# Vector-engine degree and scale computation between the layer 0 row groups and the GRU layers, with its cross-engine semaphores

A Trainium2 kernel in raw Bass, reviewed for correctness before it was run.

## The reference

~~~python
import numpy as np
import jax
import jax.numpy as jnp
def _softmax(x, axis=-1):
    return jax.nn.softmax(x, axis=axis)
def _gelu(x):
    return jax.nn.gelu(x, approximate=True)
def _silu(x):
    return jax.nn.silu(x)
def _sigmoid(x):
    return jax.nn.sigmoid(x)
def _layernorm(x, axis=-1, eps=1e-05):
    m = jnp.mean(x, axis=axis, keepdims=True)
    v = jnp.var(x, axis=axis, keepdims=True)
    return (x - m) / jnp.sqrt(v + eps)
def _scatter_add(tgt, idx, src, axis=0):
    return tgt.at[idx].add(src)
def _segment_sum(src, seg, n):
    return jax.ops.segment_sum(src, seg, n)
kernel_name = 'mk_adj_resnorm_d4_adj_r2_82d9f9'
def setup_inputs(seed: int=0):
    np.random.seed(seed)
    _w = jnp.asarray
    def _rec_inputs():
        import jax
        import jax.numpy as jnp
        _gk = jax.random.key(seed)
        x = -9.806e-05 + 1 * jax.random.normal(jax.random.fold_in(_gk, 1), (4096, 64), jnp.float32)
        _w = (1.0 + jnp.arange(4096, dtype=jnp.float32)) ** (-0.5)
        _w = _w / _w.mean()
        _pij = jnp.clip(0.000488281 * _w[:, None] * _w[None, :], 0.0, 1.0)
        _a = jax.random.uniform(jax.random.fold_in(_gk, 2), (4096, 4096)) < _pij
        _af = _a.astype(jnp.float32)
        adj = _af
        return (x, adj)
    x, adj = _rec_inputs()
    def _L0_gnn_setup():
        import jax, jax.numpy as jnp
        import numpy as np
        N, D_IN, D_OUT = (4096, 64, 64)
        MAX_NEIGH = 100
        DECAY = 0.5
        key = jax.random.key(seed)
        k1, k2, k3, k4 = jax.random.split(key, 4)
        stdv = 1.0 / np.sqrt(D_OUT)
        inputs = {'input': jax.random.normal(k1, (N, D_IN), dtype=jnp.float32), 'adj': jax.random.randint(k2, (N, N), 0, 2).astype(jnp.float32), 'weight': jax.random.uniform(k3, (D_IN, D_OUT), minval=-stdv, maxval=stdv, dtype=jnp.float32), 'bias': jax.random.uniform(k4, (D_OUT,), minval=-stdv, maxval=stdv, dtype=jnp.float32)}
        return inputs
    _L0_gnn_all = _L0_gnn_setup()
    _L0_gnn_in = {k: v for k, v in _L0_gnn_all.items() if k in ('weight', 'bias')}
    del _L0_gnn_all
    def _L1_gnn_setup():
        import jax, jax.numpy as jnp
        import numpy as np
        N, D = (6144, 64)
        def _ggc(x, adj, W, wih, whh, bih, bhh):
            m = adj @ (x @ W)
            gi = m @ wih.T + bih
            gh = x @ whh.T + bhh
            i_r, i_z, i_n = jnp.split(gi, 3, axis=-1)
            h_r, h_z, h_n = jnp.split(gh, 3, axis=-1)
            r = jax.nn.sigmoid(i_r + h_r)
            z = jax.nn.sigmoid(i_z + h_z)
            n = jnp.tanh(i_n + r * h_n)
            return (1.0 - z) * n + z * x
        key = jax.random.key(seed)
        ks = jax.random.split(key, 8)
        s = 1.0 / np.sqrt(D)
        return {'x': jax.random.normal(ks[0], (N, D), jnp.float32), 'adj': jax.random.uniform(ks[1], (N, N), jnp.float32), 'W1': jax.random.normal(ks[2], (D, D), jnp.float32) * s, 'wih1': jax.random.normal(ks[3], (3 * D, D), jnp.float32) * s, 'whh1': jax.random.normal(ks[4], (3 * D, D), jnp.float32) * s, 'bih1': jnp.zeros((3 * D,), jnp.float32), 'bhh1': jnp.zeros((3 * D,), jnp.float32), 'W2': jax.random.normal(ks[5], (D, D), jnp.float32) * s, 'wih2': jax.random.normal(ks[6], (3 * D, D), jnp.float32) * s, 'whh2': jax.random.normal(ks[7], (3 * D, D), jnp.float32) * s, 'bih2': jnp.zeros((3 * D,), jnp.float32), 'bhh2': jnp.zeros((3 * D,), jnp.float32)}
    _L1_gnn_all = _L1_gnn_setup()
    _L1_gnn_in = {k: v for k, v in _L1_gnn_all.items() if k in ('W1', 'wih1', 'whh1', 'bih1', 'bhh1', 'W2', 'wih2', 'whh2', 'bih2', 'bhh2')}
    del _L1_gnn_all
    def _L2_gnn_setup():
        import jax, jax.numpy as jnp
        import numpy as np
        N = 8192
        IN_C = 64
        OUT_C = 64
        key = jax.random.key(seed)
        k1, k2, k3 = jax.random.split(key, 3)
        g_data = jax.random.normal(k1, (N, IN_C), dtype=jnp.float32)
        g_adj = jax.random.uniform(k2, (N, N), dtype=jnp.float32)
        bound = 1.44 * np.sqrt(6.0 / (IN_C + OUT_C))
        W = jax.random.uniform(k3, (IN_C, OUT_C), dtype=jnp.float32, minval=-bound, maxval=bound)
        return {'g_data': g_data, 'g_adj': g_adj, 'W': W}
    _L2_gnn_all = _L2_gnn_setup()
    _L2_gnn_in = {k: v for k, v in _L2_gnn_all.items() if k in ('W',)}
    del _L2_gnn_all
    def _L3_gnn_setup():
        import jax, jax.numpy as jnp
        import numpy as np
        N = 8192
        F_IN = 64
        F_OUT = 64
        key = jax.random.key(seed)
        k1, k2, k3 = jax.random.split(key, 3)
        features = jax.random.normal(k1, (N, F_IN), dtype=jnp.float32)
        adj = jax.random.uniform(k2, (N, N), dtype=jnp.float32)
        W = jax.random.normal(k3, (F_OUT, 2 * F_IN), dtype=jnp.float32)
        return {'features': features, 'adj': adj, 'W': W}
    _L3_gnn_all = _L3_gnn_setup()
    _L3_gnn_in = {k: v for k, v in _L3_gnn_all.items() if k in ('W',)}
    del _L3_gnn_all
    return {'x': x, 'adj': adj, 'L0_gnn_weight': _L0_gnn_in['weight'], 'L0_gnn_bias': _L0_gnn_in['bias'], 'L1_gnn_W1': _L1_gnn_in['W1'], 'L1_gnn_wih1': _L1_gnn_in['wih1'], 'L1_gnn_whh1': _L1_gnn_in['whh1'], 'L1_gnn_bih1': _L1_gnn_in['bih1'], 'L1_gnn_bhh1': _L1_gnn_in['bhh1'], 'L1_gnn_W2': _L1_gnn_in['W2'], 'L1_gnn_wih2': _L1_gnn_in['wih2'], 'L1_gnn_whh2': _L1_gnn_in['whh2'], 'L1_gnn_bih2': _L1_gnn_in['bih2'], 'L1_gnn_bhh2': _L1_gnn_in['bhh2'], 'L2_gnn_W': _L2_gnn_in['W'], 'L3_gnn_W': _L3_gnn_in['W']}
def reference(x, adj, L0_gnn_weight, L0_gnn_bias, L1_gnn_W1, L1_gnn_wih1, L1_gnn_whh1, L1_gnn_bih1, L1_gnn_bhh1, L1_gnn_W2, L1_gnn_wih2, L1_gnn_whh2, L1_gnn_bih2, L1_gnn_bhh2, L2_gnn_W, L3_gnn_W):
    import jax
    import jax.numpy as jnp
    def _L0_gnn_ref(input, adj, weight, bias):
        import jax, jax.numpy as jnp
        import numpy as np
        N, D_IN, D_OUT = (4096, 64, 64)
        MAX_NEIGH = 100
        DECAY = 0.5
        support = input @ weight
        mask = (adj != 0).astype(support.dtype)
        rank = jnp.cumsum(mask, axis=1)
        deg = rank[:, -1:]
        k = jnp.minimum(deg, float(MAX_NEIGH))
        pos = rank - (deg - k)
        w = mask * jnp.where(pos > 0, DECAY ** (k - pos), 0.0)
        out = w @ support + bias
        return out
    def _L1_gnn_ref(x, adj, W1, wih1, whh1, bih1, bhh1, W2, wih2, whh2, bih2, bhh2):
        import jax, jax.numpy as jnp
        import numpy as np
        N, D = (6144, 64)
        def _ggc(x, adj, W, wih, whh, bih, bhh):
            m = adj @ (x @ W)
            gi = m @ wih.T + bih
            gh = x @ whh.T + bhh
            i_r, i_z, i_n = jnp.split(gi, 3, axis=-1)
            h_r, h_z, h_n = jnp.split(gh, 3, axis=-1)
            r = jax.nn.sigmoid(i_r + h_r)
            z = jax.nn.sigmoid(i_z + h_z)
            n = jnp.tanh(i_n + r * h_n)
            return (1.0 - z) * n + z * x
        h = jax.nn.relu(_ggc(x, adj, W1, wih1, whh1, bih1, bhh1))
        return jax.nn.relu(_ggc(h, adj, W2, wih2, whh2, bih2, bhh2))
    def _L2_gnn_ref(g_data, g_adj, W):
        import jax, jax.numpy as jnp
        import numpy as np
        N = 8192
        IN_C = 64
        OUT_C = 64
        n = g_adj.shape[0]
        a = g_adj + jnp.eye(n, dtype=g_adj.dtype)
        deg = a.sum(axis=1)
        dinv = jnp.where(deg > 0, deg ** (-0.5), 0.0)
        a_norm = dinv[:, None] * a * dinv[None, :]
        out = a_norm @ g_data
        out = out @ W
        return out
    def _L3_gnn_ref(features, adj, W):
        import jax, jax.numpy as jnp
        import numpy as np
        N = 8192
        F_IN = 64
        F_OUT = 64
        neigh = jnp.matmul(adj, features)
        deg = jnp.sum(adj, axis=1, keepdims=True) + 1.0
        neigh = neigh / deg
        data = jnp.concatenate([features, neigh], axis=-1)
        return jnp.matmul(data, W.T)
    x = _layernorm(x + _L0_gnn_ref(x, adj, L0_gnn_weight, L0_gnn_bias), axis=-1)
    x = _layernorm(x + _L1_gnn_ref(x, adj, L1_gnn_W1, L1_gnn_wih1, L1_gnn_whh1, L1_gnn_bih1, L1_gnn_bhh1, L1_gnn_W2, L1_gnn_wih2, L1_gnn_whh2, L1_gnn_bih2, L1_gnn_bhh2), axis=-1)
    x = _layernorm(x + _L2_gnn_ref(x, adj, L2_gnn_W), axis=-1)
    x = _layernorm(x + _L3_gnn_ref(x, adj, L3_gnn_W), axis=-1)
    return x
_drawn_inputs = setup_inputs
def setup_inputs(seed=0):
    import zlib
    import numpy as np
    out = dict(_drawn_inputs(seed))
    spreads = {'L1_gnn_bih1': (0.0, 0.445),
     'L1_gnn_bhh1': (0.0, 0.8),
     'L1_gnn_bih2': (0.0, 0.1),
     'L1_gnn_bhh2': (0.0, 0.468)}
    factors = {}
    for name, (base, spread) in spreads.items():
        noise = np.random.default_rng([zlib.crc32(name.encode()), seed]).standard_normal(out[name].shape)
        drawn = base * np.exp(spread * noise) if base else spread * noise
        out[name] = jnp.asarray(drawn.astype(out[name].dtype))
    for name, factor in factors.items():
        out[name] = (out[name] * factor).astype(out[name].dtype)
    return out
~~~

## The kernel before

This version passed the check below.

~~~python
from contextlib import ExitStack
import concourse.bass as bass
from concourse import mybir
N, D = 4096, 64
P = 128
JB = N // P
GC = 512
G = N // GC
B = GC // P
Q = G // 2
JP = JB // 2
NLOAD = 16
MAX_NEIGH = 100
STEP = 128
KEEP = 127 * STEP
CUT = KEEP - MAX_NEIGH * STEP
SCALE = 256.0
EPS = 1e-5
LAYERS = 5
EARLY = JB - 2 * GC // P
ALU = mybir.AluOpType
ACT = mybir.ActivationFunctionType
AX = mybir.AxisListType.X
F32, F16, BF16 = mybir.dt.float32, mybir.dt.float16, mybir.dt.bfloat16
FP8, I16 = mybir.dt.float8e4, mybir.dt.int16
def build(nc, a):
    with ExitStack() as ctx:
        def sb(name, shape, dt=F32):
            return ctx.enter_context(nc.sbuf_tensor(name, shape, dt))
        def ps(name, shape):
            return ctx.enter_context(nc.psum_tensor(name, shape, F32))
        def sem(name):
            return ctx.enter_context(nc.semaphore(name))
        adjT = sb("adjT", [P, Q, JB, 2 * GC], FP8)
        xm = sb("xm", [P, N])
        xrow = sb("xrow", [P, JB, D])
        hrow = sb("hrow", [P, JB, D])
        S = [sb(f"S{i}", [P, JB, 2 * D], F16) for i in range(2)]
        wgt = sb("wgt", [P, 2, 2, GC], I16)
        yT = sb("yT", [P, 2, GC])
        rz = sb("rz", [P, B, 2 * D])
        nn = sb("nn", [P, B, D])
        t1 = sb("t1", [P, B, D])
        t2 = sb("t2", [P, B, D])
        ts = sb("ts", [P, B, D])
        z = sb("z", [P, B, D])
        zc = sb("zc", [P, B, D])
        sq = sb("sq", [P, B, D])
        stat = sb("stat", [P, 3, 2 * B])
        rstd = sb("rstd", [P, 2 * B])
        mhalf = sb("mhalf", [P, JB])
        ones = sb("ones", [P, GC], BF16)
        cutw = sb("cutw", [P, P], BF16)
        degsum = sb("degsum", [P, JB])
        deg1 = sb("deg1", [P, JB])
        rdeg = sb("rdeg", [P, JB])
        scaleb = sb("scaleb", [P, B])
        dinv = sb("dinv", [P, JB])
        dinvS = sb("dinvS", [P, JB])
        consts = sb("consts", [P, 3 * P + D])
        tri = sb("tri", [P, P], BF16)
        fix = sb("fix", [P, P], BF16)
        eye8 = sb("eye8", [P, P], FP8)
        w_y = sb("w_y", [P, 2 * D])
        w_s = sb("w_s", [D, 3 * D])
        w_g = sb("w_g", [P, 2, 4 * D])
        brow = rz[0:2, :, :].rearrange("p b d -> p (b d)").rearrange("p (l c) -> p l c", l=2)
        b16 = sb("b16", [34, 2, 4 * D], F16)
        w_a = sb("w_a", [D, D])
        bias0 = sb("bias0", [P, D])
        identity = consts[:, 2 * P:3 * P]
        merge0 = consts[:, 3 * P:3 * P + D]
        V = [ps(f"V{c}", [P, GC]) for c in range(2)]
        Y = [ps(f"Y{c}", [P, GC]) for c in range(2)]
        gates = ps("gates", [P, B, 4 * D])
        turn = ps("turn", [P, GC])
        sup = ps("sup", [P, B, 2 * D])
        rowsum = [gates[:, 2 * c, :].rearrange("p (b d) -> p b d", d=D) for c in range(2)]
        wide = [hrow[:, 2 * B * i:2 * B * (i + 1), :] for i in range(3)]
        picked = [rz[:, :, :], hrow[:, 6 * B:8 * B, :].rearrange("p b d -> p (b d)").rearrange("p (b c) -> p b c", c=P)]
        load = [sem(f"load{i}") for i in range(NLOAD)]
        small_in = sem("small_in")
        gate_zero = sem("gate_zero")
        gate_in = sem("gate_in")
        gate_const = sem("gate_const")
        xT_in = [sem(f"xT_in{g}") for g in range(G)]
        ws_in = sem("ws_in")
        consts_in = sem("consts_in")
        const_ready = sem("const_ready")
        bias_added = sem("bias_added")
        v_done = [sem(f"v_done{c}") for c in range(2)]
        w_ready = [sem(f"w_ready{c}") for c in range(2)]
        v_total = [sem(f"v_total{c}") for c in range(2)]
        deg_picked = [sem(f"deg_picked{c}") for c in range(2)]
        deg_in = sem("deg_in")
        deg_step = sem("deg_step")
        dinv_pow = sem("dinv_pow")
        dinv_ready = sem("dinv_ready")
        y_done = sem("y_done")
        y_half = sem("y_half")
        y0_out = [sem(f"y0_out{c}") for c in range(2)]
        y_out = sem("y_out")
        combined = sem("combined")
        sums_read = sem("sums_read")
        rz_ready = sem("rz_ready")
        n_in = sem("n_in")
        n_ready = sem("n_ready")
        chain = sem("chain")
        var_ready = sem("var_ready")
        rstd_ready = sem("rstd_ready")
        rows0_ready = sem("rows0_ready")
        rows_ready = sem("rows_ready")
        turned = sem("turned")
        xT_ready = sem("xT_ready")
        sup_done = sem("sup_done")
        hi_ready = sem("hi_ready")
        t_ready = sem("t_ready")
        s_ready = sem("s_ready")
        stored = sem("stored")
        def adj_tile(q, jb, c):
            return adjT[:, q, jb, c * GC:(c + 1) * GC]
        TURNS = {0: 0, 1: G, 3: 2 * G}
        SUPS = {-1: 0, 0: G, 1: 2 * G}
        SPLITS = {-1: 0, 0: G, 1: 2 * G, 2: 3 * G, 3: 4 * G}
        CONSTS = 9
        block = ctx.enter_context(nc.Block())
        @block.sync
        def _(sp):
            for i, name in enumerate(("w0", "W1", "W2")):
                sp.dma_start(w_s[:, i * D:(i + 1) * D], a[name]).then_inc(ws_in, 16)
            for g in range(G - 1, -1, -1):
                sp.dma_start(xm[0:D, g * GC:(g + 1) * GC], a["xT"][:, g * GC:(g + 1) * GC]).then_inc(xT_in[g], 16)
            sp.dma_start(xrow[:, :, :], a["xrow"]).then_inc(small_in, 16)
            sp.dma_start(bias0[:, :], a["bias"].to_broadcast([P, D])).then_inc(small_in, 16)
            for half in range(2):
                rows = slice(half * D, (half + 1) * D)
                sp.dma_start(w_y[rows, 0:D], a["L2W"]).then_inc(small_in, 16)
                sp.dma_start(w_y[rows, D:2 * D], a["L3WT"][D:2 * D, :]).then_inc(small_in, 16)
            sp.dma_start(w_a[:, :], a["L3WT"][0:D, :]).then_inc(small_in, 16)
            sp.wait_ge(gate_zero, 3)
            for l in range(2):
                for src, b, rows, at in (("whh", "bhh", slice(0, D), 3 * D), ("wih", "bih", slice(D, P), 2 * D)):
                    w, row = a[f"{src}{l + 1}T"], 1 if b == "bhh" else 0
                    sp.dma_start(w_g[rows, l, 0:2 * D], w[:, 0:2 * D]).then_inc(gate_in, 16)
                    sp.dma_start(w_g[rows, l, at:at + D], w[:, 2 * D:3 * D]).then_inc(gate_in, 16)
                    sp.dma_start(brow[row:row + 1, l, 0:2 * D], a[f"{b}{l + 1}"][:, 0:2 * D]).then_inc(gate_in, 16)
                    sp.dma_start(brow[row:row + 1, l, at:at + D], a[f"{b}{l + 1}"][:, 2 * D:3 * D]).then_inc(gate_in, 16)
            for g in range(G):
                sp.wait_ge(rows_ready, 3 * G + g + 1)
                sp.dma_start(a["out"][g], xrow[:, g * B:(g + 1) * B, :]).then_inc(stored, 16)
            sp.wait_ge(stored, 16 * G)
        @block.gpsimd
        def _(pool):
            def root(n, blocks):
                pool.wait_ge(var_ready, n + 1)
                nc.gpsimd.tensor_tensor(rstd[:, 0:blocks], stat[:, 2, 0:blocks], mhalf[:, 0:blocks], ALU.pow)\
                    .then_inc(rstd_ready, 1)
            def split_rows(layer, g):
                blk = slice(g * B, (g + 1) * B)
                pool.wait_ge(rows_ready, (layer - 1) * G + g + 1)
                scale = dinvS[:, blk] if layer == 2 else scaleb[:, 0:B]
                nc.gpsimd.tensor_tensor(ts[:, :, :], xrow[:, blk, :], scale[:, :, None].to_broadcast([P, B, D]), ALU.mult)\
                    .then_inc(t_ready, 1)
                pool.wait_ge(hi_ready, SPLITS[layer] + g + 1)
                s = S[(layer + 1) % 2][:, blk, :]
                nc.gpsimd.tensor_tensor(s[:, :, D:2 * D], ts[:, :, :], s[:, :, 0:D], ALU.subtract).then_inc(s_ready, 1)
            for q in range(Q):
                for n in range(JP):
                    i = q * JP + n
                    if i >= NLOAD:
                        pool.wait_ge(load[i % NLOAD], 16 * (i // NLOAD))
                    jp = JP - 1 - n
                    pool.dma_start(adjT[:, q, 2 * jp:2 * jp + 2, :], a["adjT"][q, jp]).then_inc(load[i % NLOAD], 16)
                    if i == 6:
                        pool.wait_ge(const_ready, CONSTS)
                        pool.wait_ge(small_in, 16 * 7)
                        nc.gpsimd.tensor_tensor(xrow[:, :, :], xrow[:, :, :],
                                                bias0[:, None, :].to_broadcast([P, JB, D]), ALU.add).then_inc(bias_added, 1)
                    if q >= 1 and n == 13:
                        root(q - 1, 2 * B)
            root(Q - 1, 2 * B)
            pool.wait_ge(deg_step, 1)
            nc.gpsimd.tensor_tensor(dinv[:, :], deg1[:, :], mhalf[:, :], ALU.pow).then_inc(dinv_pow, 1)
            pool.wait_ge(dinv_ready, 2)
            for layer in (2, 3, 4):
                for g in range(G):
                    root(Q + (layer - 2) * G + g, B)
                    if layer < 4:
                        split_rows(layer, g)
        @block.scalar
        def _(act):
            act.dma_start(consts[:, :], a["consts"]).then_inc(consts_in, 16)
            def take_y(layer, g):
                e = layer * G + g
                act.wait_ge(y_done, e + 1)
                if layer == 0:
                    if g >= 2:
                        act.wait_ge(combined, g - 1)
                    nc.scalar.activation(yT[:, 0, :], Y[0][:, :], ACT.Copy).then_inc(y0_out[0], 1)
                    return
                act.wait_ge(combined, e - 1)
                if layer in (1, 2):
                    nc.scalar.activation(yT[D:P, e % 2, :], Y[e % 2][0:D, :], ACT.Copy).then_inc(y_half, 1)
                else:
                    nc.scalar.activation(yT[:, e % 2, :], Y[e % 2][:, :], ACT.Copy).then_inc(y_out, 1)
            def take_xT(layer, g):
                act.wait_ge(turned, TURNS[layer] + g + 1)
                nc.scalar.activation(xm[0:D, g * GC:(g + 1) * GC], turn[0:D, :], ACT.Copy).then_inc(xT_ready, 1)
            def hi_of_support(layer, g):
                act.wait_ge(sup_done, SUPS[layer] + g + 1)
                nc.scalar.activation(S[(layer + 1) % 2][:, g * B:(g + 1) * B, 0:D], sup[:, :, 0:D], ACT.Copy)\
                    .then_inc(hi_ready, 1)
            def hi_of_rows(layer, g):
                act.wait_ge(t_ready, (layer - 2) * G + g + 1)
                nc.scalar.activation(S[(layer + 1) % 2][:, g * B:(g + 1) * B, 0:D], ts[:, :, :], ACT.Copy)\
                    .then_inc(hi_ready, 1)
            for q in range(Q):
                for t in range(JB):
                    for c in range(2):
                        act.wait_ge(v_done[c], q * JB + t + 1)
                        nc.scalar.activation(wgt[:, c, t % 2, :], V[c][:, :], ACT.Relu).then_inc(w_ready[c], 1)
                take_y(0, 2 * q)
            def gate(layer, g):
                e = layer * G + g
                act.wait_ge(combined, e + 1)
                if e > G:
                    act.wait_ge(rows_ready, e - G)
                nc.scalar.activation(rz[:, :, :], gates[:, :, 0:2 * D], ACT.Sigmoid).then_inc(rz_ready, 1)
                act.wait_ge(n_in, e - G + 1)
                nc.scalar.activation(nn[:, :, :], t2[:, :, :], ACT.Tanh).then_inc(n_ready, 1)
            for layer in range(1, LAYERS):
                take_y(layer, 0)
                take_y(layer, 1)
                for g in range(G):
                    if layer in (1, 2):
                        gate(layer, g)
                    if layer != 1 and 1 <= g < G - 1:
                        take_y(layer, g + 1)
                    if layer == 1:
                        if g >= 1:
                            take_xT(1, g - 1)
                            hi_of_support(1, g - 1)
                        if 1 <= g < G - 1:
                            take_y(layer, g + 1)
                    if layer in (2, 3):
                        hi_of_rows(layer, g)
                    if layer == 3:
                        take_xT(3, g)
                if layer == 1:
                    take_xT(1, G - 1)
                    hi_of_support(1, G - 1)
        @block.vector
        def _(dve):
            steps = [0]
            def did(ins):
                steps[0] += 1
                ins.then_inc(chain, 1)
            def after():
                dve.wait_ge(chain, steps[0])
            def norm(n, z, zc, sq, dst, ready):
                blocks = z.shape[1]
                after()
                did(nc.vector.tensor_reduce(stat[:, 0, 0:blocks], z, AX, ALU.add))
                after()
                did(nc.vector.scalar_tensor_tensor(out=zc, in0=stat[:, 0, 0:blocks, None].to_broadcast([P, blocks, D]),
                                                   scalar=-1.0 / D, in1=z, op0=ALU.mult, op1=ALU.add))
                after()
                did(nc.vector.tensor_tensor(sq, zc, zc, ALU.mult))
                after()
                did(nc.vector.tensor_reduce(stat[:, 1, 0:blocks], sq, AX, ALU.add))
                after()
                nc.vector.tensor_scalar(stat[:, 2, 0:blocks], stat[:, 1, 0:blocks], 1.0 / D, EPS, ALU.mult, ALU.add)\
                    .then_inc(var_ready, 1)
                dve.wait_ge(rstd_ready, n + 1)
                nc.vector.tensor_tensor(dst, zc, rstd[:, 0:blocks, None].to_broadcast([P, blocks, D]), ALU.mult)\
                    .then_inc(ready, 1)
            def take_y(layer, g):
                e = layer * G + g
                if layer == 0:
                    dve.wait_ge(y_done, e + 1)
                    if g >= 2:
                        dve.wait_ge(combined, g - 1)
                    nc.vector.tensor_copy(yT[:, 1, :], Y[1][:, :]).then_inc(y0_out[1], 1)
                else:
                    dve.wait_ge(y_half, e - G + 1)
                    nc.vector.tensor_tensor(xm[D:P, g * GC:(g + 1) * GC], Y[e % 2][D:P, :], yT[D:P, e % 2, :], ALU.add)\
                        .then_inc(y_out, 1)
            def take_xT(g):
                dve.wait_ge(turned, g + 1)
                nc.vector.tensor_copy(xm[0:D, g * GC:(g + 1) * GC], turn[0:D, :]).then_inc(xT_ready, 1)
            def rows0(q):
                pair = xrow[:, 2 * q * B:(2 * q + 2) * B, :]
                if q == 0:
                    dve.wait_ge(bias_added, 1)
                dve.wait_ge(combined, 2 * q + 2)
                did(nc.vector.tensor_tensor(wide[0].rearrange("p (c b) d -> p c (b d)", c=2), gates[:, 0:4:2, :],
                                            pair.rearrange("p (c b) d -> p c (b d)", c=2), ALU.add))
                norm(q, wide[0], wide[1], wide[2], pair, rows0_ready)
            def pick_degree(q, c):
                dve.wait_ge(v_total[c], q + 1)
                nc.vector.tensor_tensor(picked[c], V[c][:, :].rearrange("p (b c) -> p b c", c=P),
                                        identity[:, None, :].to_broadcast([P, B, P]), ALU.mult)\
                    .then_inc(deg_picked[c], 1)
            def sum_degree(q):
                for c in range(2):
                    e = 2 * q + c
                    dve.wait_ge(deg_picked[c], q + 1)
                    nc.vector.tensor_reduce(degsum[:, e * B:(e + 1) * B], picked[c], AX, ALU.add).then_inc(deg_in, 1)
            def split_support(layer, g):
                n = SPLITS[layer] + (G - g if layer < 0 else g + 1)
                s = S[(layer + 1) % 2][:, g * B:(g + 1) * B, :]
                if layer <= 0:
                    dve.wait_ge(sup_done, n)
                    nc.vector.tensor_copy(s[:, :, 0:D], sup[:, :, 0:D]).then_inc(hi_ready, 1)
                dve.wait_ge(hi_ready, n)
                nc.vector.tensor_tensor(s[:, :, D:2 * D], sup[:, :, 0:D], s[:, :, 0:D], ALU.subtract)\
                    .then_inc(s_ready, 1)
            def layer0_groups(q):
                rows0(q)
                for g in (2 * q, 2 * q + 1):
                    take_xT(g)
                    split_support(0, g)
            nc.vector.memset(w_g[:, :, :], 0.0).then_inc(gate_zero, 1)
            nc.vector.memset(brow[:, :, :], 0.0).then_inc(gate_zero, 1)
            nc.vector.memset(b16[:, :, :], 0.0).then_inc(gate_zero, 1)
            nc.vector.memset(mhalf[:, :], -0.5).then_inc(const_ready, 1)
            nc.vector.memset(scaleb[:, :], SCALE).then_inc(const_ready, 1)
            nc.vector.memset(cutw[:, :], -float(CUT) / P).then_inc(const_ready, 1)
            nc.vector.memset(ones[:, :], 1.0).then_inc(const_ready, 1)
            dve.wait_ge(ws_in, 16 * 3)
            nc.vector.tensor_scalar(w_s[:, :], w_s[:, :], SCALE, None, ALU.mult).then_inc(const_ready, 1)
            dve.wait_ge(consts_in, 16)
            nc.vector.tensor_copy(tri[:, :], consts[:, 0:P]).then_inc(const_ready, 1)
            nc.vector.tensor_copy(fix[:, :], consts[:, P:2 * P]).then_inc(const_ready, 1)
            nc.vector.tensor_copy(eye8[:, :], consts[:, 2 * P:3 * P], saturate=False).then_inc(const_ready, 1)
            split_support(-1, G - 1)
            dve.wait_ge(small_in, 16 * 7)
            nc.vector.tensor_scalar(w_y[:, :], w_y[:, :], 1.0 / SCALE, None, ALU.mult).then_inc(const_ready, 1)
            for g in range(G - 2, -1, -1):
                split_support(-1, g)
            dve.wait_ge(gate_in, 16 * 16)
            nc.vector.tensor_scalar(w_g[D:P, :, :], w_g[D:P, :, :], 1.0 / SCALE, None, ALU.mult).then_inc(gate_const, 1)
            nc.vector.tensor_copy(b16[0:2, :, :], brow[:, :, :]).then_inc(gate_const, 1)
            dve.wait_ge(gate_const, 2)
            nc.vector.tensor_tensor(b16[32:34, :, :], brow[:, :, :], b16[0:2, :, :], ALU.subtract).then_inc(gate_const, 1)
            dve.wait_ge(gate_const, 3)
            for q in range(Q):
                pick_degree(q, 0)
                pick_degree(q, 1)
                take_y(0, 2 * q + 1)
                if q < Q - 1:
                    sum_degree(q)
                layer0_groups(q)
            sum_degree(Q - 1)
            dve.wait_ge(deg_in, G)
            nc.vector.tensor_scalar(deg1[:, :], degsum[:, :], -1.0 / STEP, 1.0 - CUT / STEP, ALU.mult, ALU.add)\
                .then_inc(deg_step, 1)
            dve.wait_ge(deg_step, 1)
            nc.vector.reciprocal(rdeg[:, :], deg1[:, :]).then_inc(dinv_ready, 1)
            dve.wait_ge(dinv_pow, 1)
            nc.vector.tensor_scalar(dinvS[:, :], dinv[:, :], SCALE, None, ALU.mult).then_inc(dinv_ready, 1)
            dve.wait_ge(dinv_ready, 2)
            def gated(layer, g, old):
                e = layer * G + g
                dve.wait_ge(rz_ready, e - G + 1)
                did(nc.vector.tensor_tensor(t1[:, :, :], rz[:, :, 0:D], gates[:, :, 3 * D:4 * D], ALU.mult))
                after()
                nc.vector.tensor_tensor(t2[:, :, :], t1[:, :, :], gates[:, :, 2 * D:3 * D], ALU.add).then_inc(n_in, 1)
                dve.wait_ge(n_ready, e - G + 1)
                did(nc.vector.tensor_tensor(t1[:, :, :], old, nn[:, :, :], ALU.subtract))
                after()
                did(nc.vector.tensor_tensor(t2[:, :, :], t1[:, :, :], rz[:, :, D:2 * D], ALU.mult))
                after()
                did(nc.vector.tensor_tensor(z[:, :, :], t2[:, :, :], nn[:, :, :], ALU.add))
                after()
            for layer in range(1, LAYERS):
                for g in range(G):
                    e = layer * G + g
                    blk = slice(g * B, (g + 1) * B)
                    if layer in (1, 2) and g == 0:
                        take_y(layer, 0)
                        take_y(layer, 1)
                    if layer == 1:
                        gated(1, g, xrow[:, blk, :])
                        nc.vector.tensor_scalar(hrow[:, blk, :], z[:, :, :], 0.0, None, ALU.max).then_inc(rows_ready, 1)
                        if g >= 1:
                            split_support(1, g - 1)
                        if 1 <= g < G - 1:
                            take_y(1, g + 1)
                        if g == G - 1:
                            split_support(1, g)
                        continue
                    if layer == 2:
                        gated(2, g, hrow[:, blk, :])
                        did(nc.vector.scalar_tensor_tensor(out=z[:, :, :], in0=z[:, :, :], scalar=0.0,
                                                           in1=xrow[:, blk, :], op0=ALU.max, op1=ALU.add))
                        if 1 <= g < G - 1:
                            take_y(2, g + 1)
                    if layer == 3:
                        dve.wait_ge(combined, e + 1)
                        nc.vector.tensor_tensor(t2[:, :, :], rowsum[0],
                                                dinv[:, blk, None].to_broadcast([P, B, D]), ALU.mult).then_inc(sums_read, 1)
                        dve.wait_ge(sums_read, g + 1)
                        did(nc.vector.tensor_tensor(z[:, :, :], t2[:, :, :], xrow[:, blk, :], ALU.add))
                    if layer == 4:
                        dve.wait_ge(combined, e + 1)
                        did(nc.vector.tensor_tensor(t2[:, :, :], rowsum[0],
                                                    rdeg[:, blk, None].to_broadcast([P, B, D]), ALU.mult))
                        after()
                        nc.vector.tensor_tensor(t1[:, :, :], t2[:, :, :], rowsum[1], ALU.add).then_inc(sums_read, 1)
                        dve.wait_ge(sums_read, G + g + 1)
                        did(nc.vector.tensor_tensor(z[:, :, :], t1[:, :, :], xrow[:, blk, :], ALU.add))
                    norm(Q + (layer - 2) * G + g, z[:, :, :], zc[:, :, :], sq[:, :, :], xrow[:, blk, :], rows_ready)
        @block.tensor
        def _(pe):
            def support(layer, g):
                if layer < 0:
                    pe.wait_ge(xT_in[g], 16)
                    if g < G - 1:
                        pe.wait_ge(s_ready, G - 1 - g)
                else:
                    pe.wait_ge(xT_ready, TURNS[layer] + g + 1)
                    pe.wait_ge(s_ready, SPLITS[layer] + g)
                for b in range(B):
                    c0 = g * GC + b * P
                    mm = nc.tensor.matmul(sup[:, b, 0:D], xm[0:D, c0:c0 + P],
                                          w_s[:, (layer + 1) * D:(layer + 2) * D], start=True, stop=True)
                mm.then_inc(sup_done, 1)
            def transpose_rows(layer, g):
                rows = hrow if layer == 1 else xrow
                if layer == 0:
                    pe.wait_ge(rows0_ready, g // 2 + 1)
                else:
                    pe.wait_ge(rows_ready, (layer - 1) * G + g + 1)
                n = TURNS[layer] + g
                if not isinstance(n, int) or n > 0:
                    pe.wait_ge(xT_ready, n)
                for b in range(B):
                    mm = nc.tensor.transpose(turn[0:D, b * P:(b + 1) * P], rows[:, g * B + b, :], identity)
                mm.then_inc(turned, 1)
            def combine(layer, g):
                e = layer * G + g
                if layer == 0:
                    pe.wait_ge(y0_out[g % 2], g // 2 + 1)
                    if g >= 2:
                        pe.wait_ge(rows0_ready, g // 2)
                else:
                    pe.wait_ge(y_out, e - G + 1)
                if layer == 0:
                    pass
                elif e > G and layer in (1, 2):
                    pe.wait_ge(n_in, e - G)
                elif layer >= 3:
                    pe.wait_ge(sums_read, e - 3 * G) if e > 3 * G else pe.wait_ge(n_in, 2 * G)
                if layer == 4:
                    pe.wait_ge(xT_ready, TURNS[3] + g + 1)
                for b in range(B):
                    c0 = g * GC + b * P
                    y = yT[:, g % 2, b * P:(b + 1) * P]
                    if layer == 0:
                        mm = nc.tensor.matmul(rowsum[g % 2][:, b, :], y, merge0, start=True, stop=True)
                    if layer in (1, 2):
                        l = layer - 1
                        nc.tensor.matmul(gates[:, b, :], ones[0:34, 0:P], b16[:, l, :], start=True, stop=False)
                        mm = nc.tensor.matmul(gates[:, b, :], xm[:, c0:c0 + P], w_g[:, l, :], start=False, stop=True)
                    if layer == 3:
                        mm = nc.tensor.matmul(rowsum[0][:, b, :], y, w_y[:, 0:D], start=True, stop=True)
                    if layer == 4:
                        nc.tensor.matmul(rowsum[0][:, b, :], y, w_y[:, D:2 * D], start=True, stop=True)
                        mm = nc.tensor.matmul(rowsum[1][:, b, :], xm[0:D, c0:c0 + P], w_a[:, :], start=True, stop=True)
                mm.then_inc(combined, 1)
            def weigh(q, t, c):
                if t == 0 and q >= 1:
                    pe.wait_ge(y0_out[c], q)
                jb = JB - 1 - t
                if q == 0 and t % B == 0:
                    pe.wait_ge(s_ready, t // B + 1)
                mm = nc.tensor.matmul(Y[c][:, :], S[0][:, jb, :], wgt[:, c, t % 2, :].bitcast(BF16),
                                      start=(t == 0), stop=(t == JB - 1), skip_group_check=True)
                if t == JB - 1:
                    mm.then_inc(y_done, 1)
            pe.wait_ge(const_ready, CONSTS - 1)
            support(-1, G - 1)
            for q in range(Q):
                for t in range(JB):
                    jb = JB - 1 - t
                    if t % 2 == 0:
                        i = q * JP + t // 2
                        pe.wait_ge(load[i % NLOAD], 16 * (i // NLOAD + 1))
                    for c in range(2):
                        if t == 0:
                            if q >= 1:
                                pe.wait_ge(deg_picked[c], q)
                            nc.tensor.matmul(V[c][:, :], cutw[:, :], ones[:, :], start=True, stop=False,
                                             skip_group_check=True)
                        else:
                            pe.wait_ge(w_ready[c], q * JB + t)
                            nc.tensor.matmul(V[c][:, :], fix[:, :], adj_tile(q, jb + 1, c), start=False, stop=False,
                                             skip_group_check=True)
                        nc.tensor.matmul(V[c][:, :], tri[:, :], adj_tile(q, jb, c), start=False, stop=False,
                                         skip_group_check=True).then_inc(v_done[c], 1)
                        if t >= 1:
                            weigh(q, t - 1, c)
                    if q == 0 and t % B == 0 and t < JB - B:
                        support(-1, G - 2 - t // B)
                    if q >= 1:
                        if t == 3:
                            combine(0, 2 * q - 2)
                            combine(0, 2 * q - 1)
                        if t == 11:
                            transpose_rows(0, 2 * q - 2)
                        if t == 13:
                            support(0, 2 * q - 2)
                            transpose_rows(0, 2 * q - 1)
                        if t == 15:
                            support(0, 2 * q - 1)
                for c in range(2):
                    pe.wait_ge(w_ready[c], (q + 1) * JB)
                    nc.tensor.matmul(V[c][:, :], fix[:, :], adj_tile(q, 0, c), start=False, stop=True,
                                     skip_group_check=True).then_inc(v_total[c], 1)
                    weigh(q, JB - 1, c)
            pe.wait_ge(gate_const, 3)
            pe.wait_ge(const_ready, CONSTS)
            def product(layer, g, first, last):
                if first == last:
                    return
                if first == 0:
                    if layer == 1 and g < 2:
                        pe.wait_ge(y0_out[g], Q)
                    else:
                        pe.wait_ge(y_out, (layer - 1) * G + g - 1)
                for jb in range(first, last):
                    if g < 2 and jb % B == 0:
                        pe.wait_ge(s_ready, SPLITS[layer - 1] + jb // B + 1)
                    mm = nc.tensor.matmul(Y[g % 2][:, :], S[layer % 2][:, jb, :], adj_tile(g // 2, jb, g % 2),
                                          start=(jb == 0), stop=(jb == JB - 1), skip_group_check=True)
                if last == JB:
                    if layer == 3:
                        for b in range(B):
                            mm = nc.tensor.matmul(Y[g % 2][:, b * P:(b + 1) * P], S[1][:, g * B + b, :], eye8[:, :],
                                                  start=False, stop=True, skip_group_check=True)
                    mm.then_inc(y_done, 1)
            def first_two(layer, a, b):
                for g, lo, hi, at in ((0, 0, EARLY, 0), (1, 0, EARLY, EARLY), (0, EARLY, JB, 2 * EARLY),
                                      (1, EARLY, JB, JB + EARLY)):
                    x, y = max(a, at), min(b, at + hi - lo)
                    if x < y:
                        product(layer, g, lo + x - at, lo + y - at)
            for layer in range(1, LAYERS):
                if layer == 1:
                    first_two(1, 0, 7)
                    combine(0, G - 2)
                    combine(0, G - 1)
                    first_two(1, 7, 40)
                    transpose_rows(0, G - 2)
                    first_two(1, 40, 44)
                    support(0, G - 2)
                    transpose_rows(0, G - 1)
                    first_two(1, 44, 48)
                    support(0, G - 1)
                    first_two(1, 48, 62)
                if layer == 2:
                    first_two(2, 0, 9)
                    combine(1, G - 1)
                    first_two(2, 9, 14)
                    transpose_rows(1, G - 2)
                    first_two(2, 14, 19)
                    support(1, G - 2)
                    first_two(2, 19, 38)
                    transpose_rows(1, G - 1)
                    first_two(2, 38, 42)
                    support(1, G - 1)
                    first_two(2, 42, 62)
                if layer == 3:
                    first_two(3, 0, 9)
                    combine(2, G - 1)
                    first_two(3, 9, 62)
                if layer == 4:
                    first_two(4, 0, 5)
                    combine(3, G - 1)
                    first_two(4, 5, 14)
                    transpose_rows(3, G - 2)
                    first_two(4, 14, 44)
                    transpose_rows(3, G - 1)
                    first_two(4, 44, 62)
                combine(layer, 0)
                first_two(layer, 62, 64)
                for g in range(2, G):
                    c, t, u = {1: (9, 14, 19), 2: (9, 9, 9), 3: (5, 14, 14), 4: (5, 5, 5)}[layer]
                    if g == 2:
                        c, t, u = {1: (12, 26, 30), 2: (12, 12, 12), 3: (8, 26, 26), 4: (8, 8, 8)}[layer]
                    product(layer, g, 0, c)
                    combine(layer, g - 1)
                    product(layer, g, c, t)
                    if layer in (1, 3):
                        transpose_rows(layer, g - 2)
                    product(layer, g, t, u)
                    if layer == 1:
                        support(layer, g - 2)
                    product(layer, g, u, JB)
            combine(LAYERS - 1, G - 1)
def kernel(x, adj, L0_gnn_weight, L0_gnn_bias, L1_gnn_W1, L1_gnn_wih1, L1_gnn_whh1, L1_gnn_bih1, L1_gnn_bhh1,
           L1_gnn_W2, L1_gnn_wih2, L1_gnn_whh2, L1_gnn_bih2, L1_gnn_bhh2, L2_gnn_W, L3_gnn_W):
    import numpy as np
    import concourse.bacc as bacc
    from concourse.bass_utils import run_bass_kernel_spmd
    def flat(v):
        return np.ascontiguousarray(v)
    x, adj = np.asarray(x), np.asarray(adj)
    behind = np.tril(np.ones((P, P), np.float32), -1)
    eye = np.eye(P, dtype=np.float32)
    tri = KEEP * eye - STEP * behind
    merge0 = np.concatenate([eye[0:D, 0:D]] * 2) * np.float32(2.0 ** (127 - MAX_NEIGH) / SCALE)
    arrays = {
        "adjT": flat(adj.reshape(Q, 2 * GC, JP, 2, P).transpose(0, 2, 4, 3, 1)).reshape(Q, JP, P, 4 * GC),
        "xT": flat(x.T),
        "xrow": flat(x.reshape(JB, P, D).transpose(1, 0, 2)),
        "consts": flat(np.concatenate([tri, -STEP - tri, eye, merge0], axis=1)),
        "w0": flat(L0_gnn_weight), "bias": flat(np.asarray(L0_gnn_bias).reshape(1, D)),
        "W1": flat(L1_gnn_W1), "W2": flat(L1_gnn_W2),
        "wih1T": flat(np.asarray(L1_gnn_wih1).T), "wih2T": flat(np.asarray(L1_gnn_wih2).T),
        "whh1T": flat(np.asarray(L1_gnn_whh1).T), "whh2T": flat(np.asarray(L1_gnn_whh2).T),
        "bih1": flat(np.asarray(L1_gnn_bih1).reshape(1, 3 * D)), "bhh1": flat(np.asarray(L1_gnn_bhh1).reshape(1, 3 * D)),
        "bih2": flat(np.asarray(L1_gnn_bih2).reshape(1, 3 * D)), "bhh2": flat(np.asarray(L1_gnn_bhh2).reshape(1, 3 * D)),
        "L2W": flat(L2_gnn_W), "L3WT": flat(np.asarray(L3_gnn_W).T),
    }
    nc = bacc.Bacc("TRN2", target_bir_lowering=False, num_devices=1)
    aps = {n: nc.dram_tensor(f"in_{n}", v.shape, mybir.dt.from_np(v.dtype), kind="ExternalInput").ap()
           for n, v in arrays.items()}
    aps["out"] = nc.dram_tensor("out_rows", (G, P, B * D), F32, kind="ExternalOutput").ap()
    build(nc, aps)
    r = run_bass_kernel_spmd(nc, [{f"in_{n}": v for n, v in arrays.items()}], core_ids=[0])
    rows = r.results[0]["out_rows"]
    return flat(rows.reshape(G, P, B, D).transpose(0, 2, 1, 3)).reshape(N, D)
~~~

## The change

The degree chain (sum, affine, reciprocal) becomes a helper that still runs after the last layer 0 group. The step that needs GpSimd's power result, the scaled inverse root `dinvS`, moves from before layer 1 to the start of layer 2. Layer 1 reads none of these values, so the Vector engine no longer waits for GpSimd before starting the first gated layer. GpSimd has no work in layer 1 and takes `dinvS` only in layer 2.

~~~diff
--- before.py
+++ after.py
@@ -350,17 +350,15 @@
                 take_y(0, 2 * q + 1)
                 if q < Q - 1:
                     sum_degree(q)
                 layer0_groups(q)
-            sum_degree(Q - 1)
-            dve.wait_ge(deg_in, G)
-            nc.vector.tensor_scalar(deg1[:, :], degsum[:, :], -1.0 / STEP, 1.0 - CUT / STEP, ALU.mult, ALU.add)\
-                .then_inc(deg_step, 1)
-            dve.wait_ge(deg_step, 1)
-            nc.vector.reciprocal(rdeg[:, :], deg1[:, :]).then_inc(dinv_ready, 1)
-            dve.wait_ge(dinv_pow, 1)
-            nc.vector.tensor_scalar(dinvS[:, :], dinv[:, :], SCALE, None, ALU.mult).then_inc(dinv_ready, 1)
-            dve.wait_ge(dinv_ready, 2)
+            def degrees():
+                sum_degree(Q - 1)
+                dve.wait_ge(deg_in, G)
+                nc.vector.tensor_scalar(deg1[:, :], degsum[:, :], -1.0 / STEP, 1.0 - CUT / STEP, ALU.mult, ALU.add)\
+                    .then_inc(deg_step, 1)
+                dve.wait_ge(deg_step, 1)
+                nc.vector.reciprocal(rdeg[:, :], deg1[:, :]).then_inc(dinv_ready, 1)
             def gated(layer, g, old):
                 e = layer * G + g
                 dve.wait_ge(rz_ready, e - G + 1)
                 did(nc.vector.tensor_tensor(t1[:, :, :], rz[:, :, 0:D], gates[:, :, 3 * D:4 * D], ALU.mult))
@@ -372,9 +370,14 @@
                 did(nc.vector.tensor_tensor(t2[:, :, :], t1[:, :, :], rz[:, :, D:2 * D], ALU.mult))
                 after()
                 did(nc.vector.tensor_tensor(z[:, :, :], t2[:, :, :], nn[:, :, :], ALU.add))
                 after()
+            degrees()
             for layer in range(1, LAYERS):
+                if layer == 2:
+                    dve.wait_ge(dinv_pow, 1)
+                    nc.vector.tensor_scalar(dinvS[:, :], dinv[:, :], SCALE, None, ALU.mult).then_inc(dinv_ready, 1)
+                    dve.wait_ge(dinv_ready, 2)
                 for g in range(G):
                     e = layer * G + g
                     blk = slice(g * B, (g + 1) * B)
                     if layer in (1, 2) and g == 0:
~~~

## The check

The check is the build for the chip, then a run in the instruction-level simulator with its race detector on. The run must end, and the outputs must be finite and agree with the reference within bounds. The ways it can end:

A. it passes
B. a data race: two accesses to the same memory (SBUF, PSUM or DRAM) that nothing orders, a PSUM bank conflict among them
C. a semaphore race: a wait that different increments can meet, or an increment or clear that is not ordered with a wait and can change what the wait sees
D. deadlock or hang: instructions wait on each other for ever, whether the build finds the cycle, the simulator stops, or the run times out
E. NaN or inf turns up in an output or on the way
F. wrong values: finite, but they differ from the reference by more than the check allows
G. a read of memory that was never written or still holds another tile's data, or an access out of bounds
H. the build refuses the kernel: no space, an operand or instruction that the hardware rules do not allow, or a check of the builder such as low-precision accumulation
I. the chip stops the program with an error

## The review, before the run

The instruction set and operands are unchanged. What moves is `dve.wait_ge(dinv_pow, 1)`, the `dinvS` multiply and `dve.wait_ge(dinv_ready, 2)`, past all of layer 1. The risk lies in what those waits used to order, and in whether GpSimd's longer wait can close a cycle.

**Deadlock.** GpSimd runs `root(Q - 1, 2 * B)`, waits for `deg_step` 1, runs the pow with `dinv_pow`, then stops at `pool.wait_ge(dinv_ready, 2)`. Its next loop is `for layer in (2, 3, 4)`, so it has no layer 1 work. All adjacency DMAs are issued before that point. In layer 1 the Vector engine waits on `y_half`, `rz_ready`, `n_ready`, `hi_ready` and `chain`, none of which GpSimd feeds: `hi_of_support` runs on ScalarE and `split_support(1, ...)` on Vector. Layer 2's first `norm`, which needs `rstd_ready`, comes after `dinvS`. No cycle.

**Counts.** `deg_in` gets 2 per q, so G = 8 in all against a wait of G. `deg_step` and `dinv_pow` get 1 each. `dinv_ready` gets 1 from the reciprocal and 1 from `dinvS`, and both waiters want 2. No other increment can meet that value. `if layer == 2` stands outside the `g` loop, so `dinvS` is issued once. `var_ready`, `rstd_ready` and `chain` numbering is untouched.

**`dinv`, `dinvS`, `rdeg`.**
- GpSimd writes `dinv`. Vector reads it for `dinvS` after the `dinv_pow` wait, and in layer 3 later still.
- GpSimd reads `dinvS` in `split_rows(2, g)`, after `dinv_ready` 2.
- Vector reads `rdeg` in layer 4. The reciprocal no longer has an immediate wait, but the `dinv_ready` 2 wait at layer 2 covers it. Layer 1 does not touch `rdeg`.
- `deg1` is only read after `deg_step`; the reciprocal and GpSimd's pow may read it together.

**Aliased buffers.** This is the place deserving the least trust, because `picked[0]` is `rz` and `picked[1]` is `hrow[:, 6 * B:8 * B, :]`.
- `sum_degree(Q - 1)` reads both. It still runs before layer 1, and `dve.wait_ge(deg_in, G)` proves both reductions complete.
- ScalarE first overwrites `rz` in `gate(1, 0)`, after `combined` reaches G + 1. That follows PE's `y_out` wait, and `y_out` comes from Vector's `take_y(1, 0)`, issued after the `deg_in` wait. The path does not use the removed waits.
- Vector writes the `hrow` tail at g = 6 and 7 of layer 1, also after it. The `wide` views in `hrow[0:6B]` were finished before the `deg_step` wait.
- Had `sum_degree` been moved into layer 1 behind `take_y(1, 0)`, this would have broken; it was not.

**PSUM.** The last layer 0 `rowsum` read of `gates` completes inside `rows0(Q - 1)`. `combine(1, 0)` overwrites `gates` after the same `y_out`. `V` is read only by `pick_degree`. `Y[0]` passes from PE to ScalarE to Vector through `y_done` and `y_half`. `sup` is still guarded by `s_ready`.

**Edges lost from GpSimd to layer 1.** GpSimd's earlier products reached Vector by `bias_added` (`xrow`) and `rstd_ready` (`rstd`, with the `stat` read). The next `stat` and `rstd` uses are in layer 2, ordered by `var_ready` and `rstd_ready`. The lower half of `S[1]` is written by GpSimd only after layer 2 `rows_ready`, which follows the layer 2 product and hence PE's layer 1 reads.

**First Vector instruction after the reciprocal.** `take_y(1, 0)` writes `xm[D:P, ...]` and reads `Y[0]` and `yT`. These are disjoint from `rdeg` and `deg1`, so back-to-back issue is harmless. The Trainium skill's VectorE page warns that program order alone does not protect a read after write on one engine; here every dependent pair retains a semaphore wait.

**Legality, numerics, uninitialised reads.** Shapes, dtypes, constants and arithmetic order are the same. `degrees` is called before its results are needed, and no tensor or semaphore is added.

Chances: A 95%, B 2%, C 0.5%, D 1%, E 0.3%, F 0.4%, G 0.4%, H 0.3%, I 0.1%.

Forecast: A.

## The result

The version passed the check.

## Which parts matter

Each of these was run through the same check:

- the change without its part at lines 376 to 377 (from `for layer in range(1, LAYERS):`) of the kernel before: deadlocked ("DeadlockException: Deadlock detected! / simulate(): machine quiescent with 19 timeline(s) still parked — deadlock: /   core 0 I-1479: parked on SemWait { wait: SyncWait { sync_type: semaphore, id: 156, ant_name: Some("rstd_ready"), wait_mode: sem_ge_imm, wait_value: Some(5), wait_reg: None }, receive_overhead_ns: 7 }")

## Why

The change takes one wait on GpSimd out of the path into layer 1 and places it before layer 2. It holds because layer 1 needs nothing that this wait protected, and because layer 2 still supplies `dinvS` before it waits for GpSimd's next `rstd_ready`.

**The handshake with GpSimd decides it.** On GpSimd the order is `root(Q - 1, 2 * B)`, `pool.wait_ge(deg_step, 1)`, the pow, `pool.wait_ge(dinv_ready, 2)`, and only then `root(Q + (layer - 2) * G + g, B)`. On Vector the order is `degrees()`, all of layer 1, the `if layer == 2:` block, and then the first layer 2 `norm`. That block stands ahead of `for g in range(G):`, so `dinv_ready` reaches 2 before Vector waits for a new `rstd_ready`.

The run with the part at lines 376 to 377 left out shows what the placement carries. It stopped with a wait on `rstd_ready` for the value 5. The only wait on that semaphore is `dve.wait_ge(rstd_ready, n + 1)`. The layer 0 pairs use n = 0 to 3, so 5 means n = 4 = `Q`, which is layer 2, group 0.

The waiter is Vector in that `norm`. By the code order the holder is GpSimd, standing earlier in its own stream than the `root` that would make the fifth increment. Without the `if layer == 2:` block `dinv_ready` stops at 1. If the call `degrees()` went too, `deg_step` never rises. The message fits both and does not show GpSimd's place. By the code, a stop at the same wait, there as a true cycle, follows if the block is put after the first layer 2 `norm` (not run).

The stop also shows that Vector reached layer 2 before GpSimd's fifth `rstd_ready` increment. With GpSimd held where the code order puts it, layer 1 waits for nothing that GpSimd does past that point.

**Counts.** `deg_in` gets 2 for each of 4 values of `q`, which is `G` = 8. `dinv_ready` gets one increment from the reciprocal and one from `dinvS`. The block runs once, so 2 has one meaning.

**`rz` and the tail of `hrow`.** `picked` lies over both.
- `degrees()` runs before the loop, and `dve.wait_ge(deg_in, G)` holds Vector until both last reductions are done.
- ScalarE first overwrites `rz` in `gate(1, 0)`, after `combined` reaches 9. PE's ninth `combine` waits for `y_out` 1, which Vector's `take_y(1, 0)` gives after the `deg_in` wait.
- Calling `degrees()` after the first layer 1 group would sum sigmoid values as degrees (not run).

**`rdeg` and `dinv`.** The reciprocal has lost its close wait, but layer 1 does not read `rdeg`; `dve.wait_ge(dinv_ready, 2)` at layer 2 covers the layer 4 read. `dve.wait_ge(dinv_pow, 1)` covers `dinv` for `dinvS` and for layer 3. GpSimd reads `dinvS` in `split_rows(2, g)` behind its own wait for 2.

The evidence does not settle whether the change saves time, since no timing is shown. The aliasing argument rests on the code and on the clean pass; no run weakened it.

## On a chip

The simulator pass gives no chip time, and the pow on GpSimd may now overlap Vector work with two SBUF inputs. The Trainium skill's SBUF page says such a pair contends for the shared port by an exclusive lock, under which the later one fully blocks. Nothing shown reports a chip run, so neither the gain nor the accuracy of `ACT.Sigmoid`, `ACT.Tanh` and the pow there is shown.

## The review in hindsight

The forecast was right. Two steps decided it. One was "Layer 2's first `norm`, which needs `rstd_ready`, comes after `dinvS`. No cycle." The run with a part left out stopped at just that `rstd_ready` wait. The other was following the `picked` aliases through `deg_in`, `y_out` and `combined` to the first overwrite of `rz`.

There is one false statement: "`V` is read only by `pick_degree`." ScalarE also reads it at every step through `nc.scalar.activation(wgt[:, c, t % 2, :], V[c][:, :], ACT.Relu)`. It did no harm, since the main loop over `q` is unchanged and `V` is not used after it, but the line claimed a check that a search for `V[c]` would have corrected.

The review named the aliases as the place of least trust. The run shown bears on the handshake instead; the aliases were tested by no run but the clean pass.

## What to carry to other kernels

When a wait is moved later, list what the other engine still owes beyond the matching wait on its side, and check that the moved instruction precedes the first wait for any of that. Here, with a part of the moved work missing, the stop appeared at `rstd_ready`, a semaphore the change does not touch. Convert the stuck wait's value back into a loop trip, then read the other engine's stream backwards from the increment it needs.
